# Latent attention block with a top-two mixture of experts

A Trainium2 kernel in raw Bass, and a series of changes to it. Each change is traced through the code, then its result is given.

The kernel runs five phases in turn: `project`, `attend`, `route`, `experts` and `combine`, each with its own block and explicit semaphores. `route` normalises the tokens, picks two experts for each and scatters the rows into the DRAM tensor `d["xs"]`, grouped by expert in tiles of 256 rows. In `experts`, sync fetches one tile ahead into `rows`, the tensor engine transposes and multiplies, scalar applies bias and relu, vector splits values into high and low parts and adds `b2`, and gpsimd loads weights and biases into two buffers chosen by `r`. The counts `w_used` and `b_used` start at 2 and tell gpsimd when a buffer pair is free again. `combine` gathers each token's two expert rows through `slot`, weights them, normalises and writes the output.

## The inputs

The reference program's inputs, by name, type and shape:

~~~text
L0_attn_x: float32 [4, 1024, 256]
L0_attn_W_dq: float32 [64, 256]
L0_attn_W_uq: float32 [256, 64]
L0_attn_W_dkv: float32 [64, 256]
L0_attn_W_uk: float32 [256, 64]
L0_attn_W_uv: float32 [256, 64]
L0_attn_W_o: float32 [256, 256]
L0_ffn_Wg: float32 [256, 8]
L0_ffn_gamma: float32 [8, 256]
L0_ffn_beta: float32 [8, 256]
L0_ffn_W1: float32 [8, 256, 1024]
L0_ffn_b1: float32 [8, 1024]
L0_ffn_W2: float32 [8, 1024, 256]
L0_ffn_b2: float32 [8, 256]
~~~

## The kernel

This version passes the check below. Parts that the changes do not touch are left out, as marked.

~~~python
from contextlib import ExitStack
import numpy as np
import concourse.bass as bass
from concourse import mybir
F32 = mybir.dt.float32
F32R = mybir.dt.float32r
BF16 = mybir.dt.bfloat16
ALU = mybir.AluOpType
ACT = mybir.ActivationFunctionType
AX = mybir.AxisListType
P = 128
B, T, C = 4, 1024, 256
N = B * T
NH, HS, KVL = 16, 16, 64
CT = C // P
CH = 512
NCH = T // CH
TC = CH // P
TB = T // P
GH = 4
NG = NH // GH
KR = 3 * HS
KM = KR + 2
VW = HS + 1
LN_EPS = 1e-5
SCRATCH = "Internal"
def settle(eng, sem):
    eng.wait_ge(sem, 1)
class Store:
    def __init__(self, nc, ctx, tag):
        self.nc, self.ctx, self.tag = nc, ctx, tag
    def sb(self, name, shape, dt=F32):
        return self.ctx.enter_context(self.nc.sbuf_tensor(f"{self.tag}_{name}", shape, dt))
    def ps(self, name, shape, dt=F32):
        return self.ctx.enter_context(self.nc.psum_tensor(f"{self.tag}_{name}", shape, dt))
    def sem(self, name):
        return self.ctx.enter_context(self.nc.semaphore(f"{self.tag}_{name}"))
def project(nc, d, keep):
    with ExitStack() as ctx:
# ... lines 40 to 79 left out
        PER = 16 * (6 + 6 + NG)
        with nc.Block() as block:
            @block.sync
            def _(sp):
                for dst, src in ((ident[:], d["ident"]), (keep["identb"][:], d["identb"]), (keep["mask_ts"][:], d["mask_ts"]),
                                 (keep["mask_st"][:], d["mask_st"]),
                                 (wz[:], d["wz"].rearrange("(k p) m -> p k m", p=P)),
                                 (wdq[:], d["wdq"]), (wuqT[:], d["wuqT"]),
                                 (wuq[:], d["wuq"].rearrange("(k p) m -> p k m", p=P)),
                                 (wuk[:], d["wuk"].rearrange("(k p) m -> p k m", p=P)),
                                 (wuv[:], d["wuv"].rearrange("(k p) m -> p k m", p=P)),
                                 (woT[:], d["woT"].rearrange("(k p) m -> p k m", p=P))):
                    sp.dma_start(dst, src).then_inc(w_in, 16)
                with sp.Fori(0, B) as b:
                    for u in range(2):
                        sp.wait_ge(xn_done, b * 2 + u + 1)
                        sp.dma_start(x[:, u], d["x"][bass.ds(b * T + u * CH, CH), :].rearrange("(k p) c -> p k c", p=P)
                                     ).then_inc(x_in[u], 16)
                rows = (NT + 1) * XT // P
                for r in range(0, rows, 8):
                    n = min(8, rows - r)
                    sp.dma_start(d["xs"][r * P:(r + n) * P, :].rearrange("(p k) c -> p k c", p=P),
                                 zeros[:, 0:C].unsqueeze(1).to_broadcast([P, n, C])).then_inc(blank, 16)
                sp.wait_ge(blank, 16 * -(-rows // 8))
            @block.gpsimd
            def _(pool):
                pool.memset(mhalf[:], -0.5).then_inc(consts, 1)
                pool.memset(zeros[:], 0.0).then_inc(consts, 1)
                pool.memset(ones[:].bitcast(F32), 1.0).then_inc(consts, 1)
                pool.memset(v[:, :, :, :, HS:VW], 1.0).then_inc(consts, 1)
                pool.wait_ge(consts, 4)
                with pool.Fori(0, B) as b:
                    for u in range(2):
                        pool.wait_ge(mv_done, b * 2 * TC + (u + 1) * TC)
                        settle(pool, consts)
                        pool.tensor_scalar(veps[:, u], mv[:, u, :, 1], LN_EPS, None, ALU.add).then_inc(veps_done, 1)
                        pool.wait_ge(veps_done, b * 2 + u + 1)
                        pool.tensor_tensor(rstd[:, u], veps[:, u], mhalf[:], ALU.pow).then_inc(rstd_done, 1)
            @block.vector
            def _(dve):
                dve.nop().then_inc(xn_done, 2)
                dve.nop().then_inc(lo_done, 2)
                dve.nop().then_inc(v_kept, 2)
                dve.wait_ge(a_made, 1)
                dve.tensor_copy(amat[:], psZ[0:KVL, 0:KVL]).then_inc(a_kept, 1)
                dve.wait_ge(kv_made, 1)
                dve.tensor_copy(kvw[KVL:P], psQ[KVL:P, :, 0:C]).then_inc(kv_kept, 1)
                dve.wait_ge(consts, 4)
                with dve.Fori(0, B) as b:
                    for u in range(2):
                        dve.wait_ge(x_in[u], b * 16 + 16)
                        for t in range(TC):
                            dve.bn_stats(stats[:, u, t], x[:, u, t]).then_inc(stats_done, 1)
                        dve.wait_ge(stats_done, b * 8 + (u * TC + TC))
                        settle(dve, consts)
                        for t in range(TC):
                            dve.bn_aggr(mv[:, u, t], stats[:, u, t]).then_inc(mv_done, 1)
                        dve.wait_ge(rstd_done, b * 2 + u + 1)
                        dve.wait_ge(xT_made, b * 2 + u + 1)
                        for t in range(TC):
                            ins = dve.tensor_scalar(xn[:, u, t], x[:, u, t], mv[:, u, t, 0:1], rstd[:, u, t:t + 1],
                                                    ALU.subtract, ALU.mult)
                        ins.then_inc(xn_done, 1)
                        dve.wait_ge(stored[u], b * PER + 1)
                        for m in range(4):
                            dve.wait_ge(hi_done, b * 8 + u * 4 + m + 1 + 2)
                            dve.tensor_tensor(lo[:, u, m], psQ[:, m % 2], hi[:, u, m], ALU.subtract).then_inc(lo_done, 1)
                        for t in range(0, TC, 2):
                            dve.wait_ge(v_made, b * 8 + u * 4 + t + 2)
                            dve.tensor_copy(v[:, u, t:t + 2, :, 0:HS],
                                            psV[:, t:t + 2].rearrange("p k (h w) -> p k h w", h=NH)
                                            ).then_inc(v_kept, 1)
            @block.scalar
            def _(act):
                act.nop().then_inc(hi_done, 2)
                act.nop().then_inc(xT_kept, 1)
                act.nop().then_inc(z_kept, 1)
                for u in range(2):
                    act.nop().then_inc(stored[u], 1)
                act.wait_ge(consts, 4)
                for r in range(KR, KM):
                    act.dma_start(d["ks"][:, :, r, :].rearrange("g h t -> (g h) t"), ones[0:B * NH, :].bitcast(F32)
# ... lines 162 to 195 left out
            def _(pe):
                pe.wait_ge(w_in, 16 * 11)
                for k in range(CT):
                    ins = pe.matmul(psZ[0:KVL, 0:KVL], wuq[:, k], wuk[:, k], start=(k == 0), stop=(k == CT - 1))
                ins.then_inc(a_made, 1)
                for k in range(CT):
                    pe.matmul(psQ[KVL:P, 1, 0:C], wuv[:, k], woT[:, k], start=(k == 0), stop=(k == CT - 1))
                pe.wait_ge(a_kept, 1)
                pe.matmul(psQ[KVL:P, 0, 0:C], amat[:], wdq[:], start=True, stop=True).then_inc(kv_made, 1)
                pe.wait_ge(kv_kept, 1)
                pe.nop().then_inc(xT_made, 1)
                with pe.Fori(0, B) as b:
                    for u in range(2):
                        pe.wait_ge(xn_done, b * 2 + u + 1 + 2)
                        pe.wait_ge(xT_kept, b * 2 + u + 1)
                        for t in range(TC):
                            for k in range(CT):
                                ins = pe.transpose(psX[:, k, t * P:(t + 1) * P], xn[:, u, t, k * P:(k + 1) * P], ident[:])
                        ins.then_inc(xT_made, 1)
                        pe.wait_ge(xT_kept, b * 2 + u + 1 + 1)
                        pe.wait_ge(z_kept, b * 2 + u + 1)
                        for k in range(CT):
                            ins = pe.matmul(psZ[:], wz[:, k], xnT[:, k], start=(k == 0), stop=(k == CT - 1))
                        ins.then_inc(z_made, 1)
                        pe.wait_ge(z_kept, b * 2 + u + 1 + 1)
                        for m in range(4):
                            pe.wait_ge(lo_done, b * 8 + u * 4 + m + 1)
                            r, w = ((slice(0, KVL), wuqT[:, m * P:(m + 1) * P]) if m < 2 else
                                    (slice(KVL, P), kvw[KVL:P, 0, (m - 2) * P:(m - 1) * P]))
                            pe.matmul(psQ[:, m % 2], w, z[r], start=True, stop=True).then_inc(qk_made, 1)
                        for t in range(TC):
                            pe.wait_ge(v_kept, b * 4 + u * 2 + 2)
                            pe.matmul(psV[:, t], z[KVL:P, t * P:(t + 1) * P], kvw[KVL:P, 1], start=True, stop=True
                                      ).then_inc(v_made, 1)
BLOCKS = [(c, j) for c in range(NCH) for j in range((c + 1) * TC)]
STEPS = [(c, j, p) for c, j in BLOCKS for p in range(2)]
NB, NS = len(BLOCKS), len(STEPS)
# ... lines 233 to 241 left out
UNITS = max_units()
NU = len(UNITS)
HALF = NU // 2
TURN = 12
AFTER = [[] for _ in STEPS]
# ... lines 247 to 250 left out
NSL = NG
def attend(nc, d, keep):
    with ExitStack() as ctx:
# ... lines 254 to 276 left out
        def at(b, g, per, more):
            return b * (NG * per) + (g * per + more)
        def ahead(b, g, n):
            if isinstance(b, int) and b * NG + g + n >= B * NG:
                return None
            return ((b if isinstance(b, int) else b), g + n)
        with nc.Block() as block:
# ... lines 284 to 320 left out
            def _(pool):
                pool.memset(onesb[:], 1.0).then_inc(init, 1)
                for g in range(NSL):
                    pool.memset(qg[g][:].bitcast(F32), 0.0).then_inc(init, 1)
                    pool.memset(kg[g][:].bitcast(F32), 0.0).then_inc(init, 1)
            @block.tensor
            def _(pe):
                pe.nop().then_inc(pv_done, 3)
                pe.nop().then_inc(tb_made, 1)
                pe.wait_ge(init, 1)
                pe.matmul(ps_o[:], onesb[:, 0:P], onesb[:], start=True, stop=True)
# ... lines 332 to 345 left out
                def max_turn(b, g):
                    pe.wait_ge(nh_done, at(b, g, 1, 1))
                    for i in range(TB):
                        ins = pe.transpose(ps_m[i // TC][0:2 * GH, (i % TC) * P:(i % TC + 1) * P],
                                           nh[:, i, :].bitcast(F32), ident[:])
                    ins.then_inc(mtp_made, 1)
# ... lines 352 to 377 left out
                def turn_out(b, g, c):
                    pe.wait_ge(ot_done, at(b, g, 2, c + 1))
                    pe.wait_ge(y_done, at(b, g, 2, c + 1))
                    for t in range(TC):
                        ins = pe.transpose(ps_t[:, t, :], ot[:, t * P:(t + 1) * P], ident[:])
                    ins.then_inc(tb_made, 1)
# ... lines 384 to 412 left out
            def _(act):
                act.nop().then_inc(ex_done, 2)
                def fill_mt(b, g):
                    act.wait_ge(mtp_made, at(b, g, 1, 1))
                    for i in range(2):
                        ins = act.activation(mt[:, i * CH:(i + 1) * CH], ps_m[i][0:2 * GH, :], ACT.Copy)
                    ins.then_inc(mt_done, 1)
                def keep_out(b, g, c):
                    act.wait_ge(pv_done, at(b, g, NB, 3 + TC * c))
                    act.wait_ge(tb_made, at(b, g, 2, c + 1))
                    act.activation(ot[:], ps_o[:], ACT.Copy).then_inc(ot_done, 1)
                fill_mt(0, 0)
                def body(b):
                    for g in range(NG):
                        for k, (c, j, p) in enumerate(STEPS):
                            blk = k // 2
                            act.wait_ge(st_made, at(b, g, NS, k + 1))
                            act.wait_ge(pv_done, at(b, g, NB, blk + 1))
                            off = max(0, (j - c * TC) * P)
                            act.activation(pt[:, blk % 3, 2 * p:2 * p + 2, off:CH], ps_s[k % 2][:, :, off:CH],
                                           ACT.Exp, scale=HS ** -0.5).then_inc(ex_done, 1)
                            if k == 1:
                                keep_out(b, g, 0)
                            if k == 11:
                                keep_out(b, g, 1)
                            if k == TURN and ahead(b, g, 1):
                                act.wait_ge(m_in[g % NSL], at(b, g // NSL * NSL, 32, 128))
                                fill_mt(b, g + 1)
                with act.Fori(0, B - 1) as b:
                    body(b)
                body(B - 1)
                keep_out(B, 0, 0)
            @block.vector
            def _(dve):
                dve.nop().then_inc(mx_read, 2)
                dve.nop().then_inc(y_done, 1)
                def unit(b, g, m):
                    i, piece, heads, k0, keys = UNITS[m]
# ... lines 451 to 455 left out
                    dve.tensor_reduce(pm[:, g % 2, i, piece, h:h + 3:2] if len(heads) > 1 else pm[:, g % 2, i, piece, h:h + 1],
                                      src, AX.X, ALU.max).then_inc(mx_read, 1)
                def negate(b, g):
                    q = pm[:, g % 2]
                    dve.wait_ge(mx_read, at(b, g, NU, NU + 2))
                    dve.tensor_tensor(q[:, TC:TB, 0], q[:, TC:TB, 0], q[:, TC:TB, 1], ALU.max).then_inc(pm_done, 1)
                    dve.wait_ge(pm_done, at(b, g, 1, 1))
                    if not (isinstance(b, int) and b * NG + g == 0):
                        dve.wait_ge(mtp_made, at(b, g, 1, 0))
                    dve.tensor_scalar(nh[:, :, 0:GH], q[:, :, 0], -1.0, None, ALU.mult).then_inc(nh_hi, 1)
                    dve.wait_ge(nh_hi, at(b, g, 1, 1))
                    dve.scalar_tensor_tensor(nh[:, :, GH:2 * GH], q[:, :, 0], -1.0, nh[:, :, 0:GH],
                                             ALU.mult, ALU.subtract).then_inc(nh_done, 1)
                    dve.wait_ge(nh_done, at(b, g, 1, 1))
                def normalise(b, g, c):
# ... lines 471 to 502 left out
E, K, F = 8, 2, 1024
FT = F // P
XT = 256
NT = K * N // XT + E
MOE_EPS = 1e-6
TILES = N // P
def route(nc, d, keep):
    with ExitStack() as ctx:
# ... lines 511 to 560 left out
        with nc.Block() as block:
            @block.sync
            def _(sp):
                for b in range(B):
                    sp.dma_start(xf[:, b * TB:(b + 1) * TB], d["x"][b * T:(b + 1) * T, :].rearrange("(k p) c -> p k c", p=P)
                                 ).then_inc(x_in, 16)
                for dst, src in ((wg[:], d["wg"].rearrange("(k p) e -> p k e", p=P)), (before[:], d["before"]),
                                 (ei[:], d["ei"]), (ti[:], d["ti"]), (gam[:, 0], d["gamma"]), (gam[:, 1], d["beta"])):
                    sp.dma_start(dst, src).then_inc(c_in, 16)
            @block.gpsimd
            def _(pool):
                pool.memset(mhalf[:], -0.5).then_inc(consts, 1)
                pool.memset(ones[:], 1.0).then_inc(consts, 1)
                pool.memset(ones_sq[:], 1.0).then_inc(consts, 1)
                pool.wait_ge(consts, 3)
                with pool.Fori(0, B) as b:
                    for n in range(3):
                        pool.wait_ge(aggr, b * (3 * TB) + (n + 1) * TB)
                        settle(pool, consts)
                        pool.tensor_scalar(veps[:, n], mv[:, n, :, 1], MOE_EPS if n == 2 else LN_EPS, None, ALU.add
                                           ).then_inc(ve_done, 1)
                        pool.wait_ge(ve_done, b * 3 + n + 1)
                        pool.tensor_tensor(rstd[:, n], veps[:, n], mhalf[:], ALU.pow).then_inc(rs, 1)
                pool.wait_ge(slots_in, 1)
                pool.wait_ge(xh_done, B)
                for k in range(K):
                    for t in range(TILES):
                        pool.indirect_dma_start(d["xs"], bass.IndirectOffsetOnAxis(ap=slot[:, k, t:t + 1], axis=0),
                                                xh[:, t, :], None).then_inc(scattered, 16)
                pool.wait_ge(scattered, 16 * K * TILES)
            @block.vector
            def _(dve):
                dve.wait_ge(consts, 3)
                with dve.Fori(0, B) as b:
                    def moments(n, src):
                        settle(dve, consts)
                        for t in range(TB):
                            dve.bn_stats(stats[:, n, t], src(t)).then_inc(stat, 1)
                        dve.wait_ge(stat, b * (3 * TB) + (n * TB + TB))
                        settle(dve, consts)
                        for t in range(TB):
                            dve.bn_aggr(mv[:, n, t], stats[:, n, t]).then_inc(aggr, 1)
                        dve.wait_ge(rs, b * 3 + n + 1)
                    def tile(buf, t):
                        return buf[:, bass.ds(b * TB + t, 1), :].rearrange("p o c -> p (o c)")
                    def head_tile(t):
                        return y[:, bass.ds(b * NG + 1, NG), t, :]
                    moments(0, head_tile)
                    for t in range(TB):
                        dve.tensor_scalar(yn[:, t].rearrange("p (g w) -> p g w", g=NG), head_tile(t), mv[:, 0, t, 0:1],
                                          rstd[:, 0, t:t + 1], ALU.subtract, ALU.mult).then_inc(yn_done, 1)
                    dve.wait_ge(x_in, 16 * B)
                    for t in range(TB):
                        dve.wait_ge(yn_done, b * TB + t + 1)
                        dve.tensor_tensor(head_tile(t), tile(xf, t).rearrange("p (g w) -> p g w", g=NG),
                                          yn[:, t].rearrange("p (g w) -> p g w", g=NG), ALU.add).then_inc(x1_done, 1)
                    dve.wait_ge(x1_done, b * TB + TB)
                    moments(1, head_tile)
                    dve.wait_ge(xf_kept, b + 1)
                    for t in range(TB):
                        dve.tensor_scalar(xb[:, t].rearrange("p (g w) -> p g w", g=NG), head_tile(t), mv[:, 1, t, 0:1], rstd[:, 1, t:t + 1],
                                          ALU.subtract, ALU.mult).then_inc(xf_done, 1)
                    dve.wait_ge(xf_done, b * TB + TB)
                    moments(2, lambda t: xb[:, t])
                    for t in range(TB):
                        ins = dve.tensor_scalar(tile(xh, t), xb[:, t], mv[:, 2, t, 0:1], rstd[:, 2, t:t + 1],
                                                ALU.subtract, ALU.mult)
                    ins.then_inc(xh_done, 1)
                n = 0
                def then(ins):
                    nonlocal n
                    n += 1
                    ins.then_inc(step, 1)
                    dve.wait_ge(step, n)
# ... lines 635 to 646 left out
                then(ins)
                dve.tensor_tensor(taken[:], pick[:, 0], pick[:, 1], ALU.add).then_inc(picked, 1)
                then(dve.tensor_tensor(de[:], best[:, :, 1], best[:, :, 0], ALU.subtract))
                dve.nop().then_inc(weights_in, 1)
                dve.wait_ge(exp_done, 1)
                then(dve.tensor_scalar(de[:], wgt[:, 1], 1.0, None, ALU.add))
# ... lines 653 to 671 left out
                for k in range(K):
                    then(dve.tensor_tensor(hit[:], pick[:, k], place[:], ALU.mult))
                    then(dve.tensor_reduce(slot_f[:], hit[:], AX.X, ALU.add))
                    then(dve.tensor_copy(slot[:, k], slot_f[:]))
                dve.nop().then_inc(slots_in, 1)
                for k in range(2):
                    ins = dve.tensor_tensor(edge[:, k], ident[0:E, 0:E], base_f[0:E, k:k + E], ALU.mult)
# ... lines 679 to 686 left out
            def _(act):
                act.nop().then_inc(turn_kept, 2)
                act.nop().then_inc(xf_kept, 1)
                with act.Fori(0, B) as b:
                    for t in range(TB):
                        act.wait_ge(turned, b * TB + t + 1)
                        act.wait_ge(gated, b * TB + t + 1)
                        act.activation(xfT[:, t % 2], ps_x[t % 2][:], ACT.Copy).then_inc(turn_kept, 1)
                    act.wait_ge(xh_done, b + 1)
                    act.activation(xf[:, bass.ds(b * TB, TB), :], xb[:], ACT.Copy).then_inc(xf_kept, 1)
                act.wait_ge(weights_in, 1)
                act.activation(wgt[:, 1], de[:], ACT.Exp).then_inc(exp_done, 1)
            @block.tensor
            def _(pe):
                pe.wait_ge(c_in, 16 * 6)
                pe.nop().then_inc(gated, 2)
                with pe.Fori(0, B) as b:
                    for t in range(TB + 1):
                        if t < TB:
                            pe.wait_ge(xf_done, b * TB + t + 1)
                            pe.wait_ge(turn_kept, b * TB + t + 1)
                            for k in range(CT):
                                ins = pe.transpose(ps_x[t % 2][:, k], xb[:, t, k * P:(k + 1) * P], ident[:])
                            ins.then_inc(turned, 1)
                        if t > 0:
                            pe.wait_ge(turn_kept, b * TB + (t - 1) + 1 + 2)
                            for k in range(CT):
                                ins = pe.matmul(ps_g[:, bass.ds(b * TB + (t - 1), 1), :].rearrange("p o e -> p (o e)"),
                                                xfT[:, (t - 1) % 2, k], wg[:, k], start=(k == 0), stop=(k == CT - 1))
                            ins.then_inc(gated, 1)
                pe.wait_ge(picked, 1)
                pe.matmul(ps_r[:].rearrange("p t e -> p (t e)"), before[:], taken[:].rearrange("p t e -> p (t e)"),
                          start=True, stop=True)
                pe.matmul(ps_n[:].rearrange("p t e -> p (t e)"), ones_sq[:], taken[:].rearrange("p t e -> p (t e)"),
                          start=True, stop=True).then_inc(ranked, 1)
                pe.wait_ge(owned, 1)
                for n in range(2):
                    for k in range(CT):
                        ins = pe.matmul(ps_b[:, n, k], gam[:, n, k * P:(k + 1) * P], own[:, 0], start=True, stop=True)
                ins.then_inc(gb_made, 1)
def experts(nc, d, keep):
    with ExitStack() as ctx:
# ... lines 729 to 736 left out
        rows = s.sb("rows", [P, 2, C])
        xg = s.sb("xg", [P, CT, XT])
        xT = [s.sb(f"xT{p}", [P, CT, XT], F32R) for p in "hl"]
        hf = s.sb("hf", [P, 4, XT])
        hT = [s.sb(f"hT{p}", [P, FT, XT], F32R) for p in "hl"]
        o = s.sb("o", [P, 2, C])
        ps_x = s.ps("ps_x", [P, CT, XT])
        ps_h = [s.ps(f"ps_h{i}", [P, XT]) for i in range(4)]
        ps_o = [s.ps(f"ps_o{i}", [P, C]) for i in range(2)]
        NHB = len(ps_h)
        raw_in, raw_used, w_made, w_used = s.sem("raw_in"), s.sem("raw_used"), s.sem("w_made"), s.sem("w_used")
        b_in = [s.sem(f"b_in{r}") for r in range(2)]
        rows_in, turned, xg_done, xh_done, xl_done, h_made, hf_done, hh_done, hl_done, up_done, out_made, o_done, stored = (
            s.sem(n) for n in ("rows_in", "turned", "xg_done", "xh_done", "xl_done", "h_made", "hf_done", "hh_done", "hl_done",
                               "up_done", "out_made", "o_done", "stored"))
        bv, b_used = s.sem("bv"), s.sem("b_used")
        pieces = ((0, 0), (0, 1), (1, 0))
        def each(eng, expert, tile, late=None):
            with eng.Fori(0, E // 2) as q:
                for r in range(2):
                    expert(q, r)
                    first = eng.value_load(base[0:1, bass.ds(q * 2 + r, 1)], min_val=0, max_val=NT - 1)
                    last = eng.value_load(base[0:1, bass.ds(q * 2 + (r + 1), 1)], min_val=1, max_val=NT)
                    with eng.Fori(first, last) as i:
                        tile(r, i)
                    if late:
                        late(last)
        with nc.Block() as block:
            @block.sync
            def _(sp):
                def fetch(i):
                    sp.dma_start(rows[:], d["xs"][bass.ds(i * XT, XT), :].rearrange("(k p) c -> p k c", p=P)
                                 ).then_inc(rows_in, 16)
                fetch(0)
                sp.nop().then_inc(stored, 1)
                def tile(r, i):
                    sp.wait_ge(turned, i + 1)
                    fetch(i + 1)
                    sp.wait_ge(o_done, i * 2 + 4)
                    sp.dma_start(d["xs"][bass.ds(i * XT, XT), :].rearrange("(k p) c -> p k c", p=P), o[:]
                                 ).then_inc(stored, 16)
                each(sp, lambda q, r: None, tile)
                total = sp.value_load(base[0:1, E:E + 1], min_val=1, max_val=NT)
                sp.wait_ge(stored, total * 16 + 1)
                settle(sp, rows_in)
            @block.gpsimd
            def _(pool):
                with pool.Fori(0, E // 2) as q:
                    for r in range(2):
                        e = q * 2 + r
                        pool.dma_start(raw1[:], d["w1"][bass.ds(q * 2 + r, 1)].rearrange("o (k p) f -> (o p) k f", p=P)
                                       ).then_inc(raw_in, 16)
                        pool.dma_start(raw2[:], d["w2"][bass.ds(q * 2 + r, 1)].rearrange("o (k p) c -> (o p) k c", p=P)
                                       ).then_inc(raw_in, 16)
                        pool.wait_ge(w_used, q * 2 + r + 1)
                        pool.wait_ge(b_used, q * 2 + r + 1)
                        pool.dma_start(b1[r][:], d["b1"][:, bass.ds(q * 2 + r, 1), :].rearrange("p o f -> p (o f)")
                                       ).then_inc(b_in[r], 16)
                        pool.dma_start(b2[r][:], d["b2"][bass.ds(q * 2 + r, 1), :].rearrange("o c -> (o c)").partition_broadcast(P)
                                       ).then_inc(b_in[r], 16)
                        pool.wait_ge(raw_in, q * 64 + (r + 1) * 32)
                        settle(pool, raw_in)
                        pool.tensor_copy(w1[r][0][:], raw1[:]).then_inc(bv, 1)
                        pool.tensor_copy(w2[r][0][:], raw2[:]).then_inc(bv, 1)
                        pool.wait_ge(bv, q * 4 + r * 2 + 2)
                        pool.tensor_tensor(w1[r][1][:], raw1[:], w1[r][0][:], ALU.subtract).then_inc(w_made, 1)
                        pool.tensor_tensor(w2[r][1][:], raw2[:], w2[r][0][:], ALU.subtract).then_inc(w_made, 1)
                        pool.wait_ge(w_made, q * 4 + r * 2 + 2)
            @block.tensor
            def _(pe):
                pe.nop().then_inc(w_used, 2)
                pe.nop().then_inc(up_done, 1)
                def turn(n):
                    pe.wait_ge(rows_in, n * 16)
                    pe.wait_ge(xg_done, n)
                    for t in range(XT // P):
                        for k in range(CT):
                            ins = pe.transpose(ps_x[:, k, t * P:(t + 1) * P], rows[:, t, k * P:(k + 1) * P], ident[:])
                    ins.then_inc(turned, 1)
                turn(1)
                def tile(r, i):
                    pe.wait_ge(xl_done, i + 1)
                    for f in range(FT):
                        pe.wait_ge(hf_done, i * FT + (f + 1))
                        n = 0
                        for k in range(CT):
                            for a, m in pieces:
                                ins = pe.matmul(ps_h[f % NHB][:], w1[r][a][:, k, f * P:(f + 1) * P], xT[m][:, k],
                                                start=(n == 0), stop=(n == 3 * CT - 1))
                                n += 1
                        ins.then_inc(h_made, 1)
                    turn(i + 2)
                    pe.wait_ge(o_done, i * 2 + 2)
                    for f in range(FT):
                        pe.wait_ge(hl_done, i * FT + (f + 1 + NHB))
                        for t in range(XT // P):
                            for a, m in pieces:
                                ins = pe.matmul(ps_o[t][:], hT[a][:, f, t * P:(t + 1) * P], w2[r][m][:, f],
                                                start=(f == 0 and (a, m) == pieces[0]),
                                                stop=(f == FT - 1 and (a, m) == pieces[-1]))
                    ins.then_inc(out_made, 1)
                def expert(q, r):
                    pe.wait_ge(w_made, q * 4 + r * 2 + 2)
                    settle(pe, rows_in)
                def leave(last):
                    pe.wait_ge(out_made, last)
                    pe.nop().then_inc(w_used, 1)
                each(pe, expert, tile, leave)
            @block.scalar
            def _(act):
                act.nop().then_inc(hf_done, NHB)
                act.nop().then_inc(xg_done, 1)
                def feed(i, n):
                    act.wait_ge(turned, n)
                    for k in range(CT):
                        ins = act.activation(xg[:, k], ps_x[:, k], ACT.Identity, scale=gb[:, 0, k, i], bias=gb[:, 1, k, i])
                    ins.then_inc(xg_done, 1)
                    act.wait_ge(xg_done, n + 1)
                    act.activation(xT[0][:], xg[:], ACT.Copy).then_inc(xh_done, 1)
                feed(slice(0, 1), 1)
                def tile(r, i):
                    for f in range(FT):
                        act.wait_ge(h_made, i * FT + (f + 1))
                        act.wait_ge(hl_done, i * FT + (f + 1))
                        act.activation(hf[:, f % NHB], ps_h[f % NHB][:], ACT.Relu, bias=b1[r][:, f:f + 1]).then_inc(hf_done, 1)
                    feed(bass.ds(i + 1, 1), i + 2)
                def expert(q, r):
                    act.wait_ge(b_in[r], q * 32 + 32)
                    settle(act, turned)
                each(act, expert, tile)
            @block.vector
            def _(dve):
                dve.nop().then_inc(hl_done, NHB)
                dve.nop().then_inc(o_done, 2)
                dve.nop().then_inc(b_used, 2)
                def feed(n):
                    dve.wait_ge(xh_done, n)
                    dve.tensor_tensor(xT[1][:], xg[:], xT[0][:], ALU.subtract).then_inc(xl_done, 1)
                feed(1)
                def tile(r, i):
                    for f in range(FT):
                        dve.wait_ge(hf_done, i * FT + (f + 1 + NHB))
                        dve.tensor_copy(hT[0][:, f], hf[:, f % NHB]).then_inc(hh_done, 1)
                        dve.wait_ge(hh_done, i * FT + (f + 1))
                        dve.tensor_tensor(hT[1][:, f], hf[:, f % NHB], hT[0][:, f], ALU.subtract).then_inc(hl_done, 1)
                    feed(i + 2)
                    dve.wait_ge(out_made, i + 1)
                    dve.wait_ge(stored, i * 16 + 1)
                    for t in range(XT // P):
                        dve.tensor_tensor(o[:, t], ps_o[t][:], b2[r][:], ALU.add).then_inc(o_done, 1)
                def leave(last):
                    dve.wait_ge(o_done, last * 2 + 2)
                    dve.nop().then_inc(b_used, 1)
                def expert(q, r):
                    dve.wait_ge(b_in[r], q * 32 + 32)
                    settle(dve, xh_done)
                each(dve, expert, tile, leave)
def combine(nc, d, keep):
    with ExitStack() as ctx:
        s = Store(nc, ctx, "comb")
        y, xf, wgt, slot = keep["y"], keep["xf"], keep["wgt"], keep["slot"]
        g = s.sb("g", [P, TILES, K, C])
        acc = s.sb("acc", [P, TILES, C])
        stats = s.sb("stats", [P, TILES, 6])
        mv = s.sb("mv", [P, TILES, 2])
        veps = s.sb("veps", [P, TILES])
        rstd = s.sb("rstd", [P, TILES])
        mhalf = s.sb("mhalf", [P, TB])
        zn = s.sb("zn", [P, TILES, C])
        gathered = [s.sem(f"gathered{i}") for i in range(4)]
        consts, w0, w1, w2, st, ag, ve, rs, zd, done, stored = (
            s.sem(n) for n in ("consts", "w0", "w1", "w2", "st", "ag", "ve", "rs", "zd", "done", "stored"))
        with nc.Block() as block:
            @block.gpsimd
            def _(pool):
                pool.memset(mhalf[:], -0.5).then_inc(consts, 1)
                pool.wait_ge(consts, 1)
                def roots(q):
                    tiles = slice(q * TB, (q + 1) * TB)
                    pool.wait_ge(ag, (q + 1) * TB)
                    pool.tensor_scalar(veps[:, tiles], mv[:, tiles, 1], LN_EPS, None, ALU.add).then_inc(ve, 1)
                    pool.wait_ge(ve, q + 1)
                    pool.tensor_tensor(rstd[:, tiles], veps[:, tiles], mhalf[:], ALU.pow).then_inc(rs, 1)
                for q in range(B):
                    for t in range(q * TB, (q + 1) * TB):
                        for k in range(K):
                            pool.indirect_dma_start(g[:, t, k], None, d["xs"],
                                                    bass.IndirectOffsetOnAxis(ap=slot[:, k, t:t + 1], axis=0)
                                                    ).then_inc(gathered[q], 16)
                    if q:
                        roots(q - 1)
                roots(B - 1)
            @block.vector
            def _(dve):
                for q in range(B):
                    tiles = range(q * TB, (q + 1) * TB)
                    for t in tiles:
                        dve.tensor_scalar(acc[:, t], xf[:, t], wgt[:, 2, t:t + 1], None, ALU.mult).then_inc(w0, 1)
                    dve.wait_ge(gathered[q], 16 * K * TB)
                    for t in tiles:
                        dve.wait_ge(w0, t + 1)
                        dve.scalar_tensor_tensor(acc[:, t], g[:, t, 0], wgt[:, 0, t:t + 1], acc[:, t], ALU.mult, ALU.add
                                                 ).then_inc(w1, 1)
                    for t in tiles:
                        dve.wait_ge(w1, t + 1)
                        dve.scalar_tensor_tensor(acc[:, t], g[:, t, 1], wgt[:, 1, t:t + 1], acc[:, t], ALU.mult, ALU.add
                                                 ).then_inc(w2, 1)
                    for t in tiles:
                        dve.wait_ge(w2, t + 1)
                        dve.bn_stats(stats[:, t], acc[:, t]).then_inc(st, 1)
                    for t in tiles:
                        dve.wait_ge(st, t + 1)
                        dve.bn_aggr(mv[:, t], stats[:, t]).then_inc(ag, 1)
                    dve.wait_ge(rs, q + 1)
                    for t in tiles:
                        dve.tensor_scalar(zn[:, t], acc[:, t], mv[:, t, 0:1], rstd[:, t:t + 1], ALU.subtract, ALU.mult
                                          ).then_inc(zd, 1)
                    for t in tiles:
                        dve.wait_ge(zd, t + 1)
                        z = zn[:, t].rearrange("p (g w) -> p g w", g=NG)
                        dve.tensor_tensor(z, z, y[:, q * NG + 1:(q + 1) * NG + 1, t % TB, :], ALU.add).then_inc(done, 1)
            @block.sync
            def _(sp):
                for q in range(B):
                    sp.wait_ge(done, (q + 1) * TB)
                    sp.dma_start(d["out"][q * T:(q + 1) * T, :].rearrange("(k p) c -> p k c", p=P),
                                 zn[:, q * TB:(q + 1) * TB]).then_inc(stored, 16)
                sp.wait_ge(stored, 16 * B)
_INS = ["x", "wz", "wdq", "wuqT", "wuq", "wuk", "wuv", "woT", "ident", "identb", "mask_ts", "mask_st",
        "wg", "before", "ei", "ti", "gamma", "beta", "w1", "w2", "b1", "b2"]
def build(nc, d):
    with ExitStack() as ctx:
        s = Store(nc, ctx, "keep")
        keep = {"ident": s.sb("ident", [P, P]), "identb": s.sb("identb", [P, P], BF16),
                "passed": s.sem("passed"),
                "mask_ts": s.sb("mask_ts", [P, P], BF16), "mask_st": s.sb("mask_st", [P, P], BF16)}
        project(nc, d, keep)
        keep["y"] = s.sb("y", [P, B * NG + 1, TB, GH * HS])
        attend(nc, d, keep)
        keep["xf"] = s.sb("xf", [P, TILES, C])
        keep["wgt"] = s.sb("wgt", [P, 3, TILES])
        keep["slot"] = s.sb("slot", [P, K, TILES], mybir.dt.uint32)
        keep["base"] = s.sb("base", [P, E + 1], mybir.dt.int32)
        keep["gb"] = s.sb("gb", [P, 2, CT, NT + 1])
        route(nc, d, keep)
        experts(nc, d, keep)
        combine(nc, d, keep)
def kernel(**inputs):
# ... lines 985 to 989 left out
    arrays = {
# ... lines 991 to 996 left out
        "ei": np.tile(np.arange(E, dtype=np.float32), (P, 1)),
        "ti": np.tile(np.arange(NT + 1, dtype=np.float32), (E, 1)),
        "gamma": w["gamma"], "beta": w["beta"], "w1": w["W1"], "w2": w["W2"],
        "b1": w["b1"].reshape(E, FT, P).transpose(2, 0, 1), "b2": w["b2"],
    }
    nc = bacc.Bacc("TRN2", target_bir_lowering=False, num_devices=1)
    d = {}
    for name in _INS:
        arrays[name] = np.ascontiguousarray(arrays[name])
        d[name] = nc.dram_tensor(f"in_{name}", arrays[name].shape, mybir.dt.from_np(arrays[name].dtype),
                                 kind="ExternalInput").ap()
    d["qs"] = nc.dram_tensor("qs", (B * NG, GH, KM, T), F32, kind=SCRATCH).ap()
    d["ks"] = nc.dram_tensor("ks", (B * NG, GH, KM, T), F32, kind=SCRATCH).ap()
    d["vs"] = nc.dram_tensor("vs", (B * NG, T, GH * VW), F32, kind=SCRATCH).ap()
    d["xs"] = nc.dram_tensor("xs", ((NT + 1) * XT, C), F32, kind=SCRATCH).ap()
    d["out"] = nc.dram_tensor("out_0", (N, C), F32, kind="ExternalOutput").ap()
    build(nc, d)
    r = run_bass_kernel_spmd(nc, [{f"in_{name}": arrays[name] for name in _INS}], core_ids=[0])
    return r.results[0]["out_0"].reshape(B, T, C)
~~~

## The check

Each version is built for the chip and then run in the instruction-level simulator with its race detector on. The run must end, and the outputs must be finite and agree with the reference within bounds. A version can fail by a data race (a PSUM bank conflict among them), a semaphore race, a deadlock, NaN or inf, wrong values, a read of memory that it has not written, or a refusal by the build. The simulator fills memory that was never written with NaN and refuses most reads of bytes that still belong to an earlier tile.

## Change 1, to the kernel above

~~~diff
--- before.py
+++ after.py
@@ -111,7 +111,6 @@
                 with pool.Fori(0, B) as b:
                     for u in range(2):
                         pool.wait_ge(mv_done, b * 2 * TC + (u + 1) * TC)
-                        settle(pool, consts)
                         pool.tensor_scalar(veps[:, u], mv[:, u, :, 1], LN_EPS, None, ALU.add).then_inc(veps_done, 1)
                         pool.wait_ge(veps_done, b * 2 + u + 1)
                         pool.tensor_tensor(rstd[:, u], veps[:, u], mhalf[:], ALU.pow).then_inc(rstd_done, 1)
@@ -130,9 +129,8 @@
                         dve.wait_ge(x_in[u], b * 16 + 16)
                         for t in range(TC):
                             dve.bn_stats(stats[:, u, t], x[:, u, t]).then_inc(stats_done, 1)
-                        dve.wait_ge(stats_done, b * 8 + (u * TC + TC))
-                        settle(dve, consts)
                         for t in range(TC):
+                            dve.wait_ge(stats_done, b * 8 + (u * TC + t + 1))
                             dve.bn_aggr(mv[:, u, t], stats[:, u, t]).then_inc(mv_done, 1)
                         dve.wait_ge(rstd_done, b * 2 + u + 1)
                         dve.wait_ge(xT_made, b * 2 + u + 1)
@@ -576,7 +574,6 @@
                 with pool.Fori(0, B) as b:
                     for n in range(3):
                         pool.wait_ge(aggr, b * (3 * TB) + (n + 1) * TB)
-                        settle(pool, consts)
                         pool.tensor_scalar(veps[:, n], mv[:, n, :, 1], MOE_EPS if n == 2 else LN_EPS, None, ALU.add
                                            ).then_inc(ve_done, 1)
                         pool.wait_ge(ve_done, b * 3 + n + 1)
@@ -593,12 +590,10 @@
                 dve.wait_ge(consts, 3)
                 with dve.Fori(0, B) as b:
                     def moments(n, src):
-                        settle(dve, consts)
                         for t in range(TB):
                             dve.bn_stats(stats[:, n, t], src(t)).then_inc(stat, 1)
-                        dve.wait_ge(stat, b * (3 * TB) + (n * TB + TB))
-                        settle(dve, consts)
                         for t in range(TB):
+                            dve.wait_ge(stat, b * (3 * TB) + (n * TB + t + 1))
                             dve.bn_aggr(mv[:, n, t], stats[:, n, t]).then_inc(aggr, 1)
                         dve.wait_ge(rs, b * 3 + n + 1)
                     def tile(buf, t):
@@ -773,7 +768,7 @@
                     sp.wait_ge(turned, i + 1)
                     fetch(i + 1)
                     sp.wait_ge(o_done, i * 2 + 4)
-                    sp.dma_start(d["xs"][bass.ds(i * XT, XT), :].rearrange("(k p) c -> p k c", p=P), o[:]
+                    sp.dma_start(d["os"][bass.ds(i * XT, XT), :].rearrange("(k p) c -> p k c", p=P), o[:]
                                  ).then_inc(stored, 16)
                 each(sp, lambda q, r: None, tile)
                 total = sp.value_load(base[0:1, E:E + 1], min_val=1, max_val=NT)
@@ -795,7 +790,6 @@
                         pool.dma_start(b2[r][:], d["b2"][bass.ds(q * 2 + r, 1), :].rearrange("o c -> (o c)").partition_broadcast(P)
                                        ).then_inc(b_in[r], 16)
                         pool.wait_ge(raw_in, q * 64 + (r + 1) * 32)
-                        settle(pool, raw_in)
                         pool.tensor_copy(w1[r][0][:], raw1[:]).then_inc(bv, 1)
                         pool.tensor_copy(w2[r][0][:], raw2[:]).then_inc(bv, 1)
                         pool.wait_ge(bv, q * 4 + r * 2 + 2)
@@ -837,7 +831,6 @@
                     ins.then_inc(out_made, 1)
                 def expert(q, r):
                     pe.wait_ge(w_made, q * 4 + r * 2 + 2)
-                    settle(pe, rows_in)
                 def leave(last):
                     pe.wait_ge(out_made, last)
                     pe.nop().then_inc(w_used, 1)
@@ -860,10 +853,7 @@
                         act.wait_ge(hl_done, i * FT + (f + 1))
                         act.activation(hf[:, f % NHB], ps_h[f % NHB][:], ACT.Relu, bias=b1[r][:, f:f + 1]).then_inc(hf_done, 1)
                     feed(bass.ds(i + 1, 1), i + 2)
-                def expert(q, r):
-                    act.wait_ge(b_in[r], q * 32 + 32)
-                    settle(act, turned)
-                each(act, expert, tile)
+                each(act, lambda q, r: act.wait_ge(b_in[r], q * 32 + 32), tile)
             @block.vector
             def _(dve):
                 dve.nop().then_inc(hl_done, NHB)
@@ -887,10 +877,7 @@
                 def leave(last):
                     dve.wait_ge(o_done, last * 2 + 2)
                     dve.nop().then_inc(b_used, 1)
-                def expert(q, r):
-                    dve.wait_ge(b_in[r], q * 32 + 32)
-                    settle(dve, xh_done)
-                each(dve, expert, tile, leave)
+                each(dve, lambda q, r: dve.wait_ge(b_in[r], q * 32 + 32), tile, leave)
 def combine(nc, d, keep):
     with ExitStack() as ctx:
         s = Store(nc, ctx, "comb")
@@ -920,7 +907,7 @@
                 for q in range(B):
                     for t in range(q * TB, (q + 1) * TB):
                         for k in range(K):
-                            pool.indirect_dma_start(g[:, t, k], None, d["xs"],
+                            pool.indirect_dma_start(g[:, t, k], None, d["os"],
                                                     bass.IndirectOffsetOnAxis(ap=slot[:, k, t:t + 1], axis=0)
                                                     ).then_inc(gathered[q], 16)
                     if q:
@@ -968,7 +955,6 @@
     with ExitStack() as ctx:
         s = Store(nc, ctx, "keep")
         keep = {"ident": s.sb("ident", [P, P]), "identb": s.sb("identb", [P, P], BF16),
-                "passed": s.sem("passed"),
                 "mask_ts": s.sb("mask_ts", [P, P], BF16), "mask_st": s.sb("mask_st", [P, P], BF16)}
         project(nc, d, keep)
         keep["y"] = s.sb("y", [P, B * NG + 1, TB, GH * HS])
@@ -1009,6 +995,7 @@
     d["ks"] = nc.dram_tensor("ks", (B * NG, GH, KM, T), F32, kind=SCRATCH).ap()
     d["vs"] = nc.dram_tensor("vs", (B * NG, T, GH * VW), F32, kind=SCRATCH).ap()
     d["xs"] = nc.dram_tensor("xs", ((NT + 1) * XT, C), F32, kind=SCRATCH).ap()
+    d["os"] = nc.dram_tensor("os", (NT * XT, C), F32, kind=SCRATCH).ap()
     d["out"] = nc.dram_tensor("out_0", (N, C), F32, kind="ExternalOutput").ap()
     build(nc, d)
     r = run_bass_kernel_spmd(nc, [{f"in_{name}": arrays[name] for name in _INS}], core_ids=[0])
~~~

The change drops the settle calls except sync's last in experts, makes each bn_aggr wait for its own bn_stats, moves expert results from d["xs"] to a new d["os"], and deletes the passed semaphore. Two things are to be checked: whether every d["os"] row that combine gathers has been stored beforehand, and whether each stat and stats_done threshold covers the bn_stats whose output bn_aggr reads.

For each tile `i` sync writes rows `i * XT` to `i * XT + 255` of `d["os"]` from the whole of `o`. NT is 8192/256 + 8 = 40 and `last` is at most NT, so 10240 rows are enough. `stored` starts at 1 and gains 16 per tile. `sp.wait_ge(stored, total * 16 + 1)` asks for the full sum, so every store has landed before sync leaves the block that precedes `combine`. Store and gather change tensor together and keep their indices, `bass.ds(i * XT, XT)` and `slot`. Each gathered row is therefore a stored one.

In `project`, `stats_done` gains TC = 4 per `u` and 8 per `b`. The Trainium skill's "PSUM — Partial Sum Buffer" page calls the Vector queue strict FIFO, with updates firing on completion, so `b * 8 + (u * TC + t + 1)` is reached by the `bn_stats` of that same `t`. In `route`, 8 per `n` and 24 per `b` match `b * (3 * TB) + (n * TB + t + 1)`. The dropped `settle` calls asked for a count of 1 that an earlier wait on the same engine had already passed.

Verdict: it passes the check.

Result: the version passed the check.

## Change 2, on top of change 1

This one passes the check and is taken as given; a later change starts from it.

~~~diff
--- before.py
+++ after.py
@@ -24,8 +24,6 @@
 VW = HS + 1
 LN_EPS = 1e-5
 SCRATCH = "Internal"
-def settle(eng, sem):
-    eng.wait_ge(sem, 1)
 class Store:
     def __init__(self, nc, ctx, tag):
         self.nc, self.ctx, self.tag = nc, ctx, tag
@@ -773,7 +771,6 @@
                 each(sp, lambda q, r: None, tile)
                 total = sp.value_load(base[0:1, E:E + 1], min_val=1, max_val=NT)
                 sp.wait_ge(stored, total * 16 + 1)
-                settle(sp, rows_in)
             @block.gpsimd
             def _(pool):
                 with pool.Fori(0, E // 2) as q:
~~~

## Change 3, to the kernel above

~~~diff
--- before.py
+++ after.py
@@ -576,7 +576,6 @@
                 with pool.Fori(0, B) as b:
                     for n in range(3):
                         pool.wait_ge(aggr, b * (3 * TB) + (n + 1) * TB)
-                        settle(pool, consts)
                         pool.tensor_scalar(veps[:, n], mv[:, n, :, 1], MOE_EPS if n == 2 else LN_EPS, None, ALU.add
                                            ).then_inc(ve_done, 1)
                         pool.wait_ge(ve_done, b * 3 + n + 1)
@@ -593,12 +592,10 @@
                 dve.wait_ge(consts, 3)
                 with dve.Fori(0, B) as b:
                     def moments(n, src):
-                        settle(dve, consts)
                         for t in range(TB):
                             dve.bn_stats(stats[:, n, t], src(t)).then_inc(stat, 1)
-                        dve.wait_ge(stat, b * (3 * TB) + (n * TB + TB))
-                        settle(dve, consts)
                         for t in range(TB):
+                            dve.wait_ge(stat, b * (3 * TB) + (n * TB + t + 1))
                             dve.bn_aggr(mv[:, n, t], stats[:, n, t]).then_inc(aggr, 1)
                         dve.wait_ge(rs, b * 3 + n + 1)
                     def tile(buf, t):
~~~

In route, the change removes the settle calls on consts and replaces the single stat wait in moments with one wait before each bn_aggr. Two things are to be checked: whether each stat threshold implies that the bn_stats for the same b, n and t has completed, and whether pool's reads of mv stay ordered after the bn_aggr writes through aggr.

`moments` issues all eight `bn_stats` of one `n` before its first `bn_aggr`, and each adds 1 to `stat`. A pass over `b` holds three calls, so 3 * 8 = 24 increments precede each new `b`, and 8 precede each new `n`. The Vector queue is strict FIFO and an increment attached to an instruction fires on its completion. The count `b * (3 * TB) + (n * TB + t + 1)` therefore includes the `bn_stats` that wrote `stats[:, n, t]`; for b = 1, n = 2, t = 3 it is 24 + 16 + 4 = 44.

Every `bn_aggr` adds 1 to `aggr`, and gpsimd waits for `b * (3 * TB) + (n + 1) * TB`, which is all eight writes of `mv[:, n]`. The removed `settle` behind it asked for `consts` at 1, while `pool.wait_ge(consts, 3)` stands before the loop. In the other direction, vector waits for `rs` at `b * 3 + n + 1`, which gpsimd raises only after `ve_done` shows that its read of `mv` is finished. The next `b` thus cannot overwrite `mv` or `stats` too early.

Verdict: it passes the check.

Result: the version passed the check.

## Change 4, on top of change 2

~~~diff
--- before.py
+++ after.py
@@ -781,7 +781,6 @@
                         pool.dma_start(raw2[:], d["w2"][bass.ds(q * 2 + r, 1)].rearrange("o (k p) c -> (o p) k c", p=P)
                                        ).then_inc(raw_in, 16)
                         pool.wait_ge(w_used, q * 2 + r + 1)
-                        pool.wait_ge(b_used, q * 2 + r + 1)
                         pool.dma_start(b1[r][:], d["b1"][:, bass.ds(q * 2 + r, 1), :].rearrange("p o f -> p (o f)")
                                        ).then_inc(b_in[r], 16)
                         pool.dma_start(b2[r][:], d["b2"][bass.ds(q * 2 + r, 1), :].rearrange("o c -> (o c)").partition_broadcast(P)
~~~

The change removes gpsimd's wait on b_used ahead of the DMAs that load b1[r] and b2[r] in experts. Two things are to be checked: whether the scalar engine's Relu reads of b1[r] are complete before that buffer is reloaded, and whether the vector engine's additions of b2[r] into o are complete before that buffer is reloaded.

Before it refills the buffers for expert 2, gpsimd still waits for `w_used` at 3. Two counts are given at the start, and the third comes from the tensor engine's `leave` after `pe.wait_ge(out_made, last)`, with `last` the end of expert 0. Each Relu that reads `b1[0]` raises `hf_done`; vector waits for that before it raises `hl_done`; and the second matmuls wait for `hl_done` at `i * FT + (f + 1 + NHB)`. The final `out_made` of expert 0 follows all eight Relus of its last tile, so `b1[r]` is safe.

Vector adds `b2[0]` after `dve.wait_ge(out_made, i + 1)`. For the last tile `i` this is the very count that lets `leave` go on, so the additions and the refill are released by one event. The tensor engine's own `pe.wait_ge(o_done, i * 2 + 2)`, with two counts given at the start, covers only the additions of tiles before `i`. The two additions of tile `i` take `o_done` to `i * 2 + 4`, and no wait ahead of the DMA asks for that. The DMA into `b2[0]` writes the buffer with no order against vector's read of it.

Verdict: it fails with a data race.

Result: the version failed with a data race.

~~~text
RaceCondition: Single-core race (core 0)
WRITE(moe_b20) without proper synchronization with prior op READ(moe_b20) which is DVE instruction #1485, but this WRITE is only synchronized with DVE instructions through #1482. The current op is SDMA packets on SWDGE queue 0 (qPoolDynamic) engines 0,1,2,3,4,5,6,7,8,9,10,11,12,13,14,15 (#75 on engine 0).
Prior Instruction I-8202 : DVE TensorTensor out=[dt.float32@moe_o_set+256:[[512, 128], [1, 256]]] in=[dt.float32@moe_ps_o1_set:[[256, 128], [1, 256]], dt.float32@moe_b20_set:[[256, 128], [1, 256]]] op=AluOpType.add  update:S[moe_o_done]++1
[cut]
~~~
